# A change to a kernel

A Trainium2 kernel in raw Bass. Each change is traced through the code before it is run; then its result is given, and at the end why.

## The inputs

From the reference program:

~~~python
kernel_name = 'mk_gps_d1_gnn_r8_2ac593'
~~~

The reference program's inputs, by name, type and shape:

~~~text
x: float32 [1250, 512]
src: int32 [21250]
dst: int32 [21250]
L0_gnn_W1: float32 [512, 512]
L0_gnn_b1: float32 [512]
L0_gnn_W2: float32 [512, 512]
L0_gnn_b2: float32 [512]
L0_mix_Wq: float32 [512, 512]
L0_mix_Wkv: float32 [1024, 512]
L0_ffn_ln_scale: float32 [512]
L0_ffn_ln_bias: float32 [512]
L0_ffn_shared_in_w: float32 [2048, 512]
L0_ffn_shared_out_w: float32 [512, 1024]
L0_ffn_shared_out_b: float32 [512]
L0_ffn_expert_in_w: float32 [2048, 512]
L0_ffn_expert_out_weight: float32 [8, 512, 1024]
L0_ffn_expert_out_bias: float32 [8, 512]
L0_ffn_group_gate_w: float32 [2, 512]
L0_ffn_expert_gate_w: float32 [8, 512]
L0_ffn_group_bias: float32 [2]
L0_ffn_expert_bias: float32 [8]
~~~

## The kernel

This version passes the check below. Parts that the changes do not touch are left out, as marked.

~~~python
from contextlib import ExitStack
import numpy as np
import concourse.bass as bass
from concourse import mybir
F32 = mybir.dt.float32
F16 = mybir.dt.float16
I32 = mybir.dt.int32
U32 = mybir.dt.uint32
ALU = mybir.AluOpType
ACT = mybir.ActivationFunctionType
AX = mybir.AxisListType
N_NODES, D, HEADS, HID = 1250, 512, 8, 1024
N_EDGES = 21250
P = 125
T = N_NODES // P
KB = D // 128
HB = HID // 128
EXPERTS, GROUPS, PER_GROUP = 8, 2, 4
GATES = GROUPS + EXPERTS
CHUNKS = N_EDGES // P
HALF = CHUNKS // 2
RING = 4
COLS = [(0, 417), (417, 417), (834, 416)]
# ... lines 24 to 26 left out
JW = 32
U_WK, U_WV, U_WQ, U_W1, U_W2, U_EIN, U_SIN, U_SOUT, U_EXP = 0, 1, 2, 3, 4, 5, 9, 13, 15
N_UNITS = U_EXP + 2 * EXPERTS
LATE = 8
U_LATE = N_UNITS - LATE
SLOT_WK, SLOT_WV, SLOT_WQ, SLOT_W1, SLOT_W2 = 4, 5, 6, 14, 15
SLOT_EIN, SLOT_SIN, SLOT_SOUT, SLOT_LATE = 0, 4, 11, 16 - LATE
S_X = 2.0 ** 8
S_F = 2.0 ** 6
S_W = 2.0 ** 8
S_G = 2.0 ** -4
S_H = 2.0 ** 4
# ... lines 39 to 44 left out
        self.nc, self.at, self.end = nc, start, start + size
    def put(self, name, shape, dt):
        size = int(np.prod(shape[1:])) * (2 if dt == F16 else 4)
        t = self.nc.alloc_sbuf_tensor_at(name, list(shape), dt, offset=self.at, align_bytes=4)
        self.at += (size + 3) // 4 * 4
        assert self.at <= self.end, (name, self.at, self.end)
        return t
def gps_layer(nc, d, out, hid_dram):
    with ExitStack() as ctx:
        base = (nc.sbuf_base + 31) // 32 * 32
# ... lines 55 to 57 left out
        def slots(first, n=1):
            return region(base + first * slot_bytes, n * slot_bytes)
# ... lines 60 to 62 left out
        r_f = region(r_stage.end, T * D * 4)
        r_g = region(r_f.end, 20000)
        small = region(r_g.end, nc.sbuf_usable_end - r_g.end)
# ... lines 66 to 68 left out
        def again(r):
            return region(r.end - size_of[r], size_of[r])
        size_of = {r_f: T * D * 4, r_g: 20000}
        xn = r_f.put("xn", [P, 2, T, D], F16)
        xnT = r_g.put("xnT", [128, 2, KB, N_NODES], F16)
# ... lines 74 to 76 left out
        a_row = r.put("a_row", [P, WIDE + 1], F16)
        band = r.put("band", [P, N_NODES - P + WIDE + 1], F16)
        z1 = r.put("z1", [P, 2, D], F32)
# ... lines 80 to 85 stand in the diff
        dstf = r.put("dstf", [P, CHUNKS + 2], F32)
        dst2 = r.put("dst2", [HALF, 2, P], I32)
# ... lines 88 to 102 left out
        vbuf = r.put("vbuf", [P, 2, D], F32)
# ... lines 104 to 109 left out
        r1T = slots(8, 3).put("r1T", [128, 2, KB, N_NODES], F16)
        ebuf = region(*spare).put("ebuf", [128, 2, D], F32)
# ... lines 112 to 124 stand in the diff
        mask16 = r.put("mask16", [P, T, EXPERTS], F16)
        before = r.put("before", [P, T + 1, EXPERTS], F16)
        oh8 = r.put("oh8", [P, 2, T, EXPERTS], F32)
        tk = r.put("tk", [P, 8, 2 * T], F32)
# ... lines 129 to 141 stand in the diff
        h32_s = r.put("h32_s", [128, 2, 417], F32)
        acc = slots(13).put("acc", [P, 2, D], F32)
        hsh = slots(8, 3).put("hsh", [128, HB, N_NODES], F16)
# ... lines 145 to 149 left out
        heT = again(r_g).put("heT", [128, 2, 2, HB, 128], F16)
        ident = small.put("ident", [128, 128], F16)
# ... lines 152 to 160 stand in the diff
        tabs = small.put("tabs", [1, 32], I32)
        tabf = small.put("tabf", [1, 32], F32)
# ... lines 163 to 168 left out
        node_id = small.put("node_id", [P, T], F32)
        tlo = small.put("tlo", [T, 2], F32)
        pad_row = small.put("pad_row", [128, 1], F32)
        bias9 = small.put("bias9", [EXPERTS + 1, 2, D], F16)
        eidt = small.put("eidt", [1, JW], I32)
        gidx = small.put("gidx", [128, JW], U32)
        sidx = small.put("sidx", [128, JW], U32)
        wsl = small.put("wsl", [128, JW], F32)
        gcur = small.put("gcur", [128, 2], U32)
        scur = small.put("scur", [128, 2], U32)
        ps = ctx.enter_context(nc.psum_tensor("ps", [128, 8, 512], F32))
# ... lines 180 to 183 left out
        b2_in, hid_out, acc_out, pad_out = sem("b2_in"), sem("hid_out"), sem("acc_out"), sem("pad_out")
        const_ok, const2_ok = sem("const_ok"), sem("const2_ok")
        w_scaled = sem("w_scaled")
        w_hi, w_lo = sem("w_hi"), sem("w_lo")
# ... lines 188 to 193 left out
        a_copied, a_turned, adj_out = sem("a_copied"), sem("a_turned"), sem("adj_out")
# ... lines 195 to 197 left out
        xn_hi, xn_lo = sem("xn_hi"), sem("xn_lo")
        xcol_ps, xcol_out = sem("xcol_ps"), sem("xcol_out")
        k_ps, v_ps, k_act, k_done, v_done, kv_used = (
            sem("k_ps"), sem("v_ps"), sem("k_act"), sem("k_done"), sem("v_done"), sem("kv_used"))
# ... lines 202 to 207 left out
        w2_ps, x1_done, zt_ps, ft_act, f_hi, f_lo, gate_ps, lg_done = (
            sem("w2_ps"), sem("x1_done"), sem("zt_ps"), sem("ft_act"), sem("f_hi"), sem("f_lo"),
            sem("gate_ps"), sem("lg_done"))
        ei_ps, ei_sil, ei_mul, ei_hi, ei_lo = (
            sem("ei_ps"), sem("ei_sil"), sem("ei_mul"), sem("ei_hi"), sem("ei_lo"))
        rank_in, rank_ps, hots_ok, slot_ps, slots_ok, cnt_ps, cnt_ok, eid_ok = (
            sem("rank_in"), sem("rank_ps"), sem("hots_ok"), sem("slot_ps"), sem("slots_ok"),
            sem("cnt_ps"), sem("cnt_ok"), sem("eid_ok"))
        si_ps, si_sil, si_mul, si_hi, si_lo = (
            sem("si_ps"), sem("si_sil"), sem("si_mul"), sem("si_hi"), sem("si_lo"))
# ... lines 218 to 222 left out
        sel_ok, sel_exp, identf_ok = sem("sel_ok"), sem("sel_exp"), sem("identf_ok")
# ... lines 224 to 226 left out
        def tiles(eng, step, peeled=1):
            for i in range(peeled):
                step(i)
            with eng.Fori(peeled, T // 2) as i:
                step(i)
        first_units = [(U_WK, SLOT_WK), (U_WV, SLOT_WV), (U_WQ, SLOT_WQ), (U_W1, SLOT_W1), (U_W2, SLOT_W2)]
        def later(i, b, n=1):
            return not isinstance(i, int) or 2 * i + b >= n
# ... lines 235 to 259 left out
        def _(pool):
# ... lines 261 to 292 left out
            def nodes(i, last=False):
                for b in range(2):
                    t = 2 * i + b
                    if not (last and b == 1):
                        node_low(t + 1, 1 - b)
                    pool.wait_ge(k_act, t + 1)
                    pool.sem_inc(passed, 1)
                    pool.tensor_tensor(kbuf[:, b, :], ekey[:, b, :], kbuf[:, b, :], ALU.add).then_inc(k_done, 1)
                    pool.wait_ge(k_done, t + 1)
                    pool.sem_inc(passed, 1)
                    pool.tensor_tensor(ksum[:, :], ksum[:, :], kbuf[:, b, :], ALU.add).then_inc(ksum_c, 1)
                    if isinstance(i, int) and i < 2 and t >= 1:
                        low_part(*first_units[t + 1])
# ... lines 306 to 314 left out
            def add_att(i):
                for b in range(2):
                    t = 2 * i + b
                    pool.tensor_tensor(x_sb[:, t, :], x_sb[:, t, :], b2b[:, :], ALU.add).then_inc(att_added, 1)
# ... lines 319 to 324 left out
            def ein_low(i):
                for b in range(2):
                    for j in range(2):
                        n = 2 * (2 * i + b) + j
                        pool.wait_ge(ei_hi, n + 1)
                        pool.tensor_tensor(he[:, b, 1, j * 512:(j + 1) * 512], h32[:, j, :],
                                           he[:, b, 0, j * 512:(j + 1) * 512], ALU.subtract).then_inc(ei_lo, 1)
            tiles(pool, ein_low)
            pool.wait_ge(w2_ps, T)
            pool.iota(iop[:, :], [[1, 128]], base=0, channel_multiplier=0, **exact).then_inc(const2_ok, 1)
            def sin_low(u):
                for m2 in range(2):
                    for c, (at, w) in enumerate(COLS):
                        n = 3 * m2 + c
# ... lines 339 to 345 stand in the diff
            pool.memset(pad0[:, :], 0.0).then_inc(pad_ok, 1)
            pool.wait_ge(hid_out, 16 * T)
            pool.wait_ge(slots_ok, 1)
            def fetch(i, b):
                j = 2 * i + b
                pool.tensor_copy(gcur[:, b:b + 1], gidx[:, bass.ds(j, 1)]).then_inc(idx_ok, 1)
                pool.wait_ge(idx_ok, j + 1)
                pool.sem_inc(passed, 1)
                pool.indirect_dma_start(
                    out=got[:, b, :], out_offset=None, in_=hid_dram[:, :],
                    in_offset=bass.IndirectOffsetOnAxis(ap=gcur[:, b:b + 1], axis=0)).then_inc(got_ok[b], 16)
            def put(i, b):
                j = 2 * i + b
                pool.tensor_copy(scur[:, b:b + 1], sidx[:, bass.ds(j, 1)]).then_inc(idx2_ok, 1)
                pool.wait_ge(idx2_ok, j + 1)
                pool.wait_ge(y_ok, j + 1)
                if later(i, b):
                    pool.wait_ge(added, 16 * j)
                pool.sem_inc(passed, 1)
                pool.indirect_dma_start(
                    out=out[:, :], out_offset=bass.IndirectOffsetOnAxis(ap=scur[:, b:b + 1], axis=0),
                    in_=y[:, b, :], in_offset=None, compute_op=ALU.add).then_inc(added, 16)
# ... lines 368 to 385 left out
        def _(act):
            def split_hi(u, slot, half=None):
                half = u % 2 if half is None else half
                act.wait_ge(stage_in, 16 * (u + 1))
                act.activation(wslots[:, slot, 0, :], stage[:, half, :], ACT.Copy, scale=S_W).then_inc(w_hi, 1)
# ... lines 391 to 399 left out
            act.activation(bias9[:, 0, :], bias_in[:, :], ACT.Copy, scale=S_W).then_inc(bias_hi, 1)
            act.activation(b1s[:, :], b1[:, :], ACT.Copy, scale=S_G).then_inc(par_ok, 1)
            act.activation(lns[:, :, :], lnp[:, :, :], ACT.Copy, scale=S_F).then_inc(par_ok, 1)
# ... lines 403 to 405 left out
            def normal(t, b, reused):
                if reused:
                    act.wait_ge(xn_lo, t - 1)
                act.activation(z1[:, b, :], x_sb[:, t, :], ACT.Identity, scale=r1[:, 6, bass.ds(t, 1)],
# ... lines 410 to 415 stand in the diff
                    if not (last and b == 1):
                        normal(t + 1, 1 - b, later(i, b))
                    end = act.value_load(tabs[0:1, bass.ds(t + 1, 1)], min_val=1, max_val=T * (HALF + 1))
                    act.wait_ge(hot_used, end + RING)
                    if later(i, b):
# ... lines 421 to 430 stand in the diff
                        act.wait_ge(kv_used, t - 1)
                    act.activation(ekey[:, b, :], ps[0:P, 3, :], ACT.Relu,
                                   scale=-1 / (S_X * S_W)).then_inc(k_neg, 1)
# ... lines 434 to 451 stand in the diff
                nodes(i)
            nodes(T // 2 - 1, last=True)
            def queries(i):
                for m2 in range(2):
                    for c, (at, w) in enumerate(COLS):
                        n = 3 * m2 + c
                        bank = [0, 1, 2, 3, 6, 7][n]
# ... lines 459 to 461 left out
                        act.activation(ebuf[:, n % 2, 0:w], ps[:, bank, 0:w], ACT.Relu,
                                       scale=-1 / (S_X * S_W)).then_inc(q_neg, 1)
                        act.activation(qT[:, 2 * i + m2, at:at + w], ps[:, bank, 0:w], ACT.Relu,
                                       scale=1 / (S_X * S_W))
# ... lines 466 to 540 left out
            act.wait_ge(hid_out, 16 * (T - 2))
            store_hidden(T - 2, 0)
# ... lines 543 to 579 stand in the diff
                    t = 2 * i + b
                    act.wait_ge(so_done, t + 1)
                    act.dma_start(out[bass.ds(t * P, P), :], acc[:, b, :]).then_inc(acc_out, 16)
# ... lines 583 to 588 stand in the diff
                if later(i, b, 2):
                    act.wait_ge(ex_ps, j - 1)
                act.activation(heT[:, b, 0, :, :], ps16[:, 4 + 2 * b, :].rearrange("p (h n) -> p h n", h=HB),
                               ACT.Copy).then_inc(ht_hi, 1)
            def weighted(i, b):
# ... lines 594 to 597 left out
                act.activation(y[:, b, :], ps[:, b, :], ACT.Copy, scale=wsl[:, bass.ds(j, 1)]).then_inc(y_ok, 1)
# ... lines 599 to 612 left out
        def _(dve):
            steps = [0]
            def link(ins):
                steps[0] += 1
                ins.then_inc(dve_c, 1)
                dve.wait_ge(dve_c, steps[0])
            def split_lo(u, slot, half=None):
                half = u % 2 if half is None else half
                dve.wait_ge(w_hi, u + 1)
                dve.scalar_tensor_tensor(out=wslots[:, slot, 1, :], in0=stage[:, half, :], scalar=S_W,
                                         in1=wslots[:, slot, 0, :], op0=ALU.mult, op1=ALU.subtract)\
                   .then_inc(w_lo, 1)
# ... lines 625 to 789 left out
            def norm2(i):
                for b in range(2):
# ... lines 792 to 806 left out
                    dve.tensor_tensor(fT[:, 1, :, bass.ds(t * P, P)], ft[:, b, :, :],
                                      fT[:, 0, :, bass.ds(t * P, P)], ALU.subtract).then_inc(f_lo, 1)
                    if isinstance(i, int) and i == 0:
                        split_lo(U_SOUT + b, SLOT_SOUT + b)
            tiles(dve, norm2, peeled=2)
# ... lines 812 to 821 stand in the diff
                return ap.broadcast_to((P, T, n))
            pg = PER_GROUP
# ... lines 824 to 940 stand in the diff
                for b in range(2):
                    t = 2 * i + b
# ... lines 943 to 945 left out
                    dve.scalar_tensor_tensor(out=acc[:, b, :], in0=ps[0:P, 6 + b, :], scalar=1 / (S_H * S_W),
                                             in1=x_sb[:, t, :], op0=ALU.mult, op1=ALU.add).then_inc(so_done, 1)
# ... lines 948 to 967 left out
        def _(pe):
            def product(out_ap, left, right, blocks, start=True, stop=True):
                for k in range(blocks):
                    for lh, rh in ((0, 0), (0, 1), (1, 0)):
                        ins = pe.matmul(out_ap, left(lh, k), right(rh, k), start=start and k + lh + rh == 0,
                                        stop=stop and k == blocks - 1 and lh == 1)
                return ins
            def weight(slot, h, k, at=0, n=512):
                return wslots[:, slot, h, k * 512 + at:k * 512 + at + n] if isinstance(at, int) else \
                    wslots[:, slot, h, bass.ds(at + k * 512, n)]
# ... lines 978 to 985 left out
            def state(t, b, first):
                pe.wait_ge(k_done, t + 1)
                pe.wait_ge(v_done, t + 1)
                for a in range(KB):
                    ins = pe.matmul(ps[:, 5, a * 128:(a + 1) * 128], kbuf[:, b, a * 128:(a + 1) * 128],
# ... lines 991 to 997 stand in the diff
                        pe.wait_ge(a_copied, t)
                    for c in range(3):
                        at = N_NODES - P + c * 417
                        pe.matmul(ps[0:P, c, 0:417], ident[0:P, 0:P], band[:, bass.ds(at - t * P, 417)],
                                  start=True, stop=True)
                    first = pe.value_load(tabs[0:1, bass.ds(t, 1)], min_val=0, max_val=T * (HALF + 1))
                    end = pe.value_load(tabs[0:1, bass.ds(t + 1, 1)], min_val=1, max_val=T * (HALF + 1))
                    with pe.Fori(first, end) as v:
                        pe.wait_ge(hot_ready, v + 1)
                        for q in range(2):
                            place = (v % RING) * 2 + q
                            for c in range(3):
                                ins = pe.matmul(ps[0:P, c, 0:417], hot_dst[:, place, 0:P],
# ... lines 1011 to 1042 stand in the diff
                ins = pe.matmul(ps[:, 4, 2 * a:2 * a + 2], ksum[:, a * 128:(a + 1) * 128], onesf[0:P, :],
                                start=True, stop=True)
            ins.then_inc(ksum_ps, 1)
            pe.wait_ge(adj_out, T)
            pe.wait_ge(k_act, T)
            pe.wait_ge(v_done, T)
            pe.wait_ge(w_lo, U_WQ + 1)
# ... lines 1050 to 1117 left out
            def norm2(i):
                for b in range(2):
# ... lines 1120 to 1122 left out
                    product(ps[0:P, 4 + b, :], lambda h, k: r1T[:, h, k, bass.ds(t * P, P)],
                            lambda h, k: weight(SLOT_W2, h, k), KB).then_inc(w2_ps, 1)
                    if later(i, b):
                        gates(t - 1, 1 - b, later(i, b, 2))
                        ein(t - 1, later(i, b, 2))
                    turn2(t, b, later(i, b))
# ... lines 1129 to 1147 stand in the diff
                        if not first or n >= 3:
                            pe.wait_ge(si_mul, 6 * u + n - 2)
                        for half in range(2):
                            ins = product(
                                ps[:, 2 * c + half, 0:w],
                                lambda h, k: wslots[:, SLOT_SIN + u, h,
# ... lines 1154 to 1162 stand in the diff
                ins = pe.matmul(ps[0:EXPERTS, [6, 7, 0][t // 4], (t % 4) * P:(t % 4 + 1) * P], mask16[:, t, :],
                                ident[0:P, 0:P], start=True, stop=True)
            ins.then_inc(cnt_ps, 1)
            pe.wait_ge(cnt_ok, 3)
            pe.wait_ge(si_lo, 24)
            pe.wait_ge(w_lo, U_SOUT + 2)
# ... lines 1169 to 1256 left out
~~~

## The check

Each version is built for the chip and then run in the instruction-level simulator with its race detector on. The run must end, and the outputs must be finite and agree with the reference within bounds. A version can fail by a data race, a semaphore race, a deadlock, NaN or inf, wrong values, a read of memory that it has not written, or a refusal by the build. The simulator fills memory that was never written with NaN and refuses most reads of bytes that still belong to an earlier tile.

## Change 1, to the kernel above

~~~diff
--- before.py
+++ after.py
@@ -80,6 +80,8 @@
         ekey = r.put("ekey", [P, 2, D], F32)
         ksum = r.put("ksum", [P, D], F32)
         bias_in = r.put("bias_in", [EXPERTS + 1, D], F32)
+        b1 = r.put("b1", [128, KB], F32)
+        lnp = r.put("lnp", [128, 2, KB], F32)
         srci = r.put("srci", [P, CHUNKS], I32)
         dsti = r.put("dsti", [P, CHUNKS], I32)
         srcf = r.put("srcf", [P, CHUNKS + 2], F32)
@@ -112,13 +114,12 @@
         att = region(*spare).put("att", [P, 2, D], F32)
         rbuf = region(*spare).put("rbuf", [128, 2, 417], F32)
         adjT = region(r_q.end - 424, 3 * slot_bytes + 424).put("adjT", [P, T, N_NODES], F16)
-        fT = again(r_f).put("fT", [128, 2, KB, N_NODES], F16)
+        r = again(r_f)
+        fT = r.put("fT", [128, 2, KB, N_NODES], F16)
+        lg = r.put("lg", [P, T, GATES], F32)
         r = again(r_g)
         z2 = r.put("z2", [P, 2, D], F32)
         ft = r.put("ft", [128, 2, KB, P], F32)
-        hot_p = r.put("hot_p", [P, 2 * T, 128], F16)
-        hot_j = r.put("hot_j", [P, 2 * T, 4, JW], F16)
-        lg = r.put("lg", [P, T, GATES], F32)
         identf = r.put("identf", [128, 128], F32)
         r = region(*spare)
         cntT = r.put("cntT", [EXPERTS + 1, N_NODES], F16)
@@ -129,13 +130,15 @@
         r = slots(14)
         sil = r.put("sil", [P, 2, D], F32)
         h32 = r.put("h32", [P, 2, D], F32)
-        r = slots(8, 2)
+        r = slots(14, 2)
         rt = r.put("rt", [P, 12, T, EXPERTS], F32)
         iop = r.put("iop", [128, 128], F32)
         thr = r.put("thr", [P, JW + 1], F32)
         ge16 = r.put("ge16", [P, 2 * T, JW + 1], F16)
         c16 = r.put("c16", [P, 2 * T], F16)
         padw = r.put("padw", [128, JW], F32)
+        hot_p = r.put("hot_p", [P, 2 * T, 128], F16)
+        hot_j = r.put("hot_j", [P, 2 * T, 4, JW], F16)
         he = slots(13).put("he", [P, 2, 2, HID], F16)
         r = slots(13)
         sil_s = r.put("sil_s", [128, 2, 417], F32)
@@ -152,9 +155,7 @@
         tri = small.put("tri", [128, 128], F16)
         ones = small.put("ones", [128, 128], F16)
         onesf = small.put("onesf", [128, 2], F32)
-        b1 = small.put("b1", [128, KB], F32)
         b1s = small.put("b1s", [128, KB], F32)
-        lnp = small.put("lnp", [128, 2, KB], F32)
         lns = small.put("lns", [128, 2, KB], F32)
         gw = small.put("gw", [128, KB, GATES], F32)
         gb = small.put("gb", [P, GATES], F32)
@@ -339,7 +340,6 @@
                         pool.wait_ge(si_hi, 6 * u + n + 1)
                         pool.tensor_tensor(hsl[:, 2 * u + m2, at:at + w], h32_s[:, n % 2, 0:w],
                                            hsh[:, 2 * u + m2, at:at + w], ALU.subtract).then_inc(si_lo, 1)
-            pool.wait_ge(slots_ok, 1)
             with pool.Fori(0, 4) as u:
                 sin_low(u)
             pool.wait_ge(si_ps, 24)
@@ -410,6 +410,11 @@
                                bias=r1[:, 7, bass.ds(t, 1)]).then_inc(z1_ok, 1)
                 act.wait_ge(z1_ok, t + 1)
                 act.activation(xn[:, 0, t, :], z1[:, b, :], ACT.Copy).then_inc(xn_hi, 1)
+            def node_columns(t):
+                act.wait_ge(xcol_ps, t + 1)
+                act.activation(xnT[:, :, :, bass.ds(t * P, P)],
+                               ps[:, 6:8, 0:4 * P].rearrange("p a (k n) -> p a k n", k=KB),
+                               ACT.Copy).then_inc(xcol_out, 1)
             def nodes(i, last=False):
                 for b in range(2):
                     t = 2 * i + b
@@ -421,10 +426,6 @@
                         act.wait_ge(a_turned, t)
                     act.activation(a_row[:, 0:WIDE].rearrange("p (c w) -> p c w", c=3),
                                    ps[0:P, 0:3, 0:417], ACT.Copy).then_inc(a_copied, 1)
-                    act.wait_ge(xcol_ps, t + 1)
-                    act.activation(xnT[:, :, :, bass.ds(t * P, P)],
-                                   ps[:, 6:8, 0:4 * P].rearrange("p a (k n) -> p a k n", k=KB),
-                                   ACT.Copy).then_inc(xcol_out, 1)
                     act.wait_ge(k_ps, t + 1)
                     if later(i, b, 2):
                         act.wait_ge(ksum_c, t - 1)
@@ -434,18 +435,21 @@
                     act.activation(kbuf[:, b, :], ps[0:P, 3, :], ACT.Relu, scale=1 / (S_X * S_W))
                     act.wait_ge(k_neg, t + 1)
                     act.activation(ekey[:, b, :], ekey[:, b, :], ACT.Exp, scale=-1.0).then_inc(k_act, 1)
-                    act.wait_ge(v_ps, t + 1)
-                    act.activation(vbuf[:, b, :], ps[0:P, 4, :], ACT.Copy,
-                                   scale=1 / (S_X * S_W * N_NODES)).then_inc(v_done, 1)
                     act.wait_ge(a_turned, t + 1)
                     v = ps16[0:P, 6:8, 0:640].rearrange("p a (s c) -> p a s c", c=128)[:, :, :, 0:P]
                     o = adjT[:, :, bass.ds(t * P, P)].rearrange("p (a s) c -> p a s c", a=2)
                     act.activation(o, v, ACT.Copy).then_inc(adj_out, 1)
+                    act.wait_ge(v_ps, t + 1)
+                    act.activation(vbuf[:, b, :], ps[0:P, 4, :], ACT.Copy,
+                                   scale=1 / (S_X * S_W * N_NODES)).then_inc(v_done, 1)
+                    if not (last and b == 1):
+                        node_columns(t + 1)
                     if isinstance(i, int) and i < 2 and t >= 1:
                         scale_and_split_hi(*first_units[t + 1])
             scale_and_split_hi(*first_units[0])
             normal(0, 0, False)
             scale_and_split_hi(*first_units[1])
+            node_columns(0)
             nodes(0)
             nodes(1)
             with act.Fori(2, T // 2 - 1) as i:
@@ -543,37 +547,43 @@
             ein_high(T - 1, 1, 0)
             ein_silu(T - 1, 1, 1, True)
             ein_high(T - 1, 1, 1)
-            for u in range(2):
-                split_hi(U_EXP + u, u)
             store_hidden(T - 1, 1)
+            act.wait_ge(hid_out, 16 * T)
+            def expert_units(u, n):
+                for q in range(n):
+                    split_hi(2 * u + (U_EXP + q), 2 * u + q, (U_EXP + q) % 2)
+            def sin(u, m2, c):
+                at, w = COLS[c]
+                n = 3 * m2 + c
+                act.wait_ge(si_ps, 6 * u + n + 1)
+                if not isinstance(u, int) or u or n >= 2:
+                    act.wait_ge(si_mul, 6 * u + n - 1)
+                act.activation(sil_s[:, n % 2, 0:w], ps[:, 2 * c, 0:w], ACT.Silu,
+                               scale=1 / (S_F * S_W)).then_inc(si_sil, 1)
+                act.wait_ge(si_mul, 6 * u + n + 1)
+                act.activation(hsh[:, 2 * u + m2, at:at + w], h32_s[:, n % 2, 0:w], ACT.Copy).then_inc(si_hi, 1)
+            sin(0, 0, 0)
             act.wait_ge(sel_ok, 1)
             act.activation(rt[:, 2, :, 0:PER_GROUP], rt[:, 1, :, 0:PER_GROUP], ACT.Exp).then_inc(sel_exp, 1)
-            act.wait_ge(hid_out, 16 * T)
-            act.wait_ge(slots_ok, 1)
-            act.wait_ge(eid_ok, 1)
-            def sin(u, first):
-                split_hi(U_EXP + 2 + u, 2 + u)
-                for m2 in range(2):
-                    for c, (at, w) in enumerate(COLS):
-                        n = 3 * m2 + c
-                        act.wait_ge(si_ps, 6 * u + n + 1)
-                        if not first or n >= 2:
-                            act.wait_ge(si_mul, 6 * u + n - 1)
-                        act.activation(sil_s[:, n % 2, 0:w], ps[:, 2 * c, 0:w], ACT.Silu,
-                                       scale=1 / (S_F * S_W)).then_inc(si_sil, 1)
-                        act.wait_ge(si_mul, 6 * u + n + 1)
-                        act.activation(hsh[:, 2 * u + m2, at:at + w], h32_s[:, n % 2, 0:w], ACT.Copy)\
-                            .then_inc(si_hi, 1)
-            sin(0, True)
-            with act.Fori(1, 4) as u:
-                sin(u, False)
+            sin(0, 0, 1)
+            sin(0, 0, 2)
+            expert_units(0, 2)
+            for c in range(3):
+                sin(0, 1, c)
+            with act.Fori(1, 3) as u:
+                expert_units(u, 2)
+                for n in range(6):
+                    sin(u, n // 3, n % 3)
+            expert_units(3, 1)
+            for n in range(6):
+                sin(3, n // 3, n % 3)
             act.wait_ge(cnt_ps, 1)
             for g, n in ((0, 4), (1, 4), (2, 2)):
                 act.activation(cntT[0:EXPERTS, g * 500:g * 500 + n * P], ps[0:EXPERTS, [6, 7, 0][g], 0:n * P],
                                ACT.Copy, scale=S_H).then_inc(cnt_ok, 1)
             act.wait_ge(pad_ok, 1)
             act.dma_start(out[N_NODES:N_NODES + 128, :], pad0[:, :]).then_inc(pad_out, 16)
-            for u in range(6, 2 * EXPERTS - LATE):
+            for u in range(7, 2 * EXPERTS - LATE):
                 split_hi(U_EXP + u, u)
             def sout(i):
                 for b in range(2):
@@ -583,6 +593,7 @@
             with act.Fori(0, T // 2) as i:
                 sout(i)
             act.wait_ge(acc_out, 16 * T)
+            act.wait_ge(slots_ok, 1)
             def turned_hi(i, b):
                 j = 2 * i + b
                 act.wait_ge(tr_ps, j + 1)
@@ -812,10 +823,6 @@
             logits(T - 1)
             for j in range(2):
                 ein_product(T - 1, 1, j, True)
-            for u in range(2):
-                split_lo(U_EXP + u, u)
-            dve.wait_ge(const2_ok, 1)
-            dve.wait_ge(lg_done, T)
             def plane(k, n=EXPERTS):
                 return rt[:, k, :, 0:n]
             def wide(ap, n):
@@ -824,117 +831,151 @@
             in1st, in2nd, best = rt[:, 0, :, 0:1], rt[:, 0, :, 1:2], rt[:, 0, :, 2:3]
             second, total, inv = rt[:, 0, :, 3:4], rt[:, 0, :, 4:5], rt[:, 0, :, 5:6]
             c1, c2 = rt[:, 0, :, 6:7], rt[:, 0, :, 7:8]
-            link(dve.tensor_tensor(in2nd, lg[:, :, 1:2], lg[:, :, 0:1], ALU.is_gt))
-            link(dve.tensor_scalar(in1st, in2nd, -1.0, 1.0, ALU.mult, ALU.add))
-            link(dve.tensor_tensor(plane(3, pg), lg[:, :, 2:2 + pg], wide(in1st, pg), ALU.mult))
-            link(dve.tensor_tensor(plane(4, pg), lg[:, :, 2 + pg:2 + 2 * pg], wide(in2nd, pg), ALU.mult))
-            link(dve.tensor_tensor(plane(3, pg), plane(3, pg), plane(4, pg), ALU.add))
-            link(dve.tensor_reduce(best, plane(3, pg), AX.X, ALU.max))
-            dve.tensor_tensor(plane(1, pg), plane(3, pg), wide(best, pg), ALU.subtract).then_inc(sel_ok, 1)
-            link(dve.tensor_scalar(rt[:, 5, 0, 0:pg], iop[0:P, 0:pg], -1.0, float(pg), ALU.mult, ALU.add))
             rank4 = rt[:, 5, 0:1, 0:pg].broadcast_to((P, T, pg))
-            dve.wait_ge(sel_exp, 1)
-            link(dve.tensor_reduce(total, plane(2, pg), AX.X, ALU.add))
-            link(dve.reciprocal(inv, total))
-            link(dve.tensor_tensor(plane(2, pg), plane(2, pg), wide(inv, pg), ALU.mult))
+            slot_f, j_f, p_f, lo_f = tk[:, 0, :], tk[:, 1, :], tk[:, 2, :], tk[:, 3, :]
             def choose(probs, value, hot):
                 link(dve.tensor_reduce(value, probs, AX.X, ALU.max))
                 link(dve.tensor_tensor(hot, probs, wide(value, pg), ALU.is_equal))
                 link(dve.tensor_tensor(hot, hot, rank4, ALU.mult))
                 link(dve.tensor_reduce(total, hot, AX.X, ALU.max))
                 link(dve.tensor_tensor(hot, hot, wide(total, pg), ALU.is_equal))
-            choose(plane(2, pg), best, plane(3, pg))
-            link(dve.scalar_tensor_tensor(out=plane(6, pg), in0=plane(3, pg), scalar=-2.0, in1=plane(2, pg),
-                                          op0=ALU.mult, op1=ALU.add))
-            choose(plane(6, pg), second, plane(4, pg))
-            link(dve.tensor_tensor(total, best, second, ALU.add))
-            link(dve.tensor_scalar(total, total, 1e-8, None, ALU.add))
-            link(dve.reciprocal(inv, total))
-            link(dve.tensor_tensor(c1, best, inv, ALU.mult))
-            link(dve.tensor_tensor(c2, second, inv, ALU.mult))
-            for k in range(2):
-                dve.tensor_tensor(oh8[:, k, :, 0:pg], plane(3 + k, pg), wide(in1st, pg), ALU.mult)
-                link(dve.tensor_tensor(oh8[:, k, :, pg:], plane(3 + k, pg), wide(in2nd, pg), ALU.mult))
-            link(dve.tensor_tensor(mask16[:, :, :], oh8[:, 0, :, :], oh8[:, 1, :, :], ALU.add))
-            link(dve.memset(before[:, 0, :], 0.0))
-            for t in range(T):
-                link(dve.tensor_tensor(before[:, t + 1, :], before[:, t, :], mask16[:, t, :], ALU.add))
-            dve.nop().then_inc(rank_in, 1)
-            dve.memset(cntT[:, :], S_H)
-            link(dve.tensor_scalar(thr[:, :], iop[0:P, 0:JW + 1], 128.0, None, ALU.mult))
-            dve.nop().then_inc(const2_ok, 1)
-            dve.wait_ge(rank_ps, 1)
-            taken = rt[:, 7, :, :].rearrange("p t e -> p (t e)").rearrange("p (e k) -> p e k", e=EXPERTS)
-            link(dve.tensor_tensor(
-                taken, ps[0:P, 6, 128:136].rearrange("p (e k) -> p e k", k=1).broadcast_to((P, EXPERTS, T)),
-                thr[:, 0:T].rearrange("p (e k) -> p e k", e=1).broadcast_to((P, EXPERTS, T)), ALU.is_gt))
-            n_e, incl, start_e, ones8 = rt[:, 8, 0, :], rt[:, 8, 1, :], rt[:, 8, 2, :], rt[:, 8, 3, :]
-            link(dve.tensor_reduce(n_e, taken, AX.X, ALU.add))
-            link(dve.tensor_scalar(n_e, n_e, 1.0, None, ALU.max))
-            link(dve.memset(ones8, 1.0))
-            link(dve.tensor_tensor_scan(incl, ones8, n_e, 0.0, ALU.mult, ALU.add))
-            link(dve.tensor_tensor(start_e, incl, n_e, ALU.subtract))
-            eids = rt[0:1, 10:12, :, :].rearrange("p a t e -> p (a t e)")
-            hits = ge16[0:1, 0:8, :].rearrange("p a b -> p (a b)")[:, 0:JW * (EXPERTS - 1)]\
-                .rearrange("p (j e) -> p j e", j=JW)
-            link(dve.tensor_tensor(
-                hits, rt[0:1, 8, 2:3, 1:EXPERTS].broadcast_to((1, JW, EXPERTS - 1)),
-                iop[0:1, 0:JW].rearrange("p (j e) -> p j e", e=1).broadcast_to((1, JW, EXPERTS - 1)), ALU.is_le))
-            link(dve.tensor_reduce(eids[:, 0:JW], hits, AX.X, ALU.add))
-            dve.tensor_copy(eidt[:, :], eids[:, 0:JW]).then_inc(eid_ok, 1)
-            link(dve.tensor_scalar(rt[:, 8, 4, :], start_e, 128.0, None, ALU.mult))
-            link(dve.tensor_tensor(plane(6), ps[0:P, 6, 0:T * EXPERTS].rearrange("p (t e) -> p t e", t=T),
-                                   rt[:, 8, 4:5, :].broadcast_to((P, T, EXPERTS)), ALU.add))
-            slot_f, j_f, p_f, lo_f = tk[:, 0, :], tk[:, 1, :], tk[:, 2, :], tk[:, 3, :]
-            for k in range(2):
-                link(dve.tensor_tensor(plane(7), oh8[:, k, :, :], plane(6), ALU.mult))
-                link(dve.tensor_reduce(slot_f[:, k * T:(k + 1) * T], plane(7), AX.X, ALU.add))
-            link(dve.tensor_tensor(ge16[:, :, :],
-                                   slot_f.rearrange("p (n j) -> p n j", j=1).broadcast_to((P, 2 * T, JW + 1)),
-                                   thr[:, :].rearrange("p (n j) -> p n j", n=1).broadcast_to((P, 2 * T, JW + 1)),
-                                   ALU.is_ge))
-            link(dve.tensor_reduce(j_f, ge16[:, :, 1:], AX.X, ALU.add))
-            link(dve.scalar_tensor_tensor(out=p_f, in0=j_f, scalar=-128.0, in1=slot_f, op0=ALU.mult, op1=ALU.add))
-            dve.tensor_tensor(hot_p[:, :, :],
-                              iop[0:P, :].rearrange("p (n j) -> p n j", n=1).broadcast_to((P, 2 * T, 128)),
-                              p_f.rearrange("p (n j) -> p n j", j=1).broadcast_to((P, 2 * T, 128)), ALU.is_equal)
-            link(dve.tensor_tensor(hot_j[:, :, 3, :], ge16[:, :, 0:JW], ge16[:, :, 1:], ALU.subtract))
-            link(dve.tensor_copy(tk[:, 4, 0:T].rearrange("p (t o) -> p t o", o=1), c1))
-            link(dve.tensor_copy(tk[:, 4, T:2 * T].rearrange("p (t o) -> p t o", o=1), c2))
-            link(dve.tensor_copy(c16[:, :], tk[:, 4, :]))
-            link(dve.tensor_tensor(lo_f, tk[:, 4, :], c16[:, :], ALU.subtract))
-            def spread(ap):
-                return ap.rearrange("p (n j) -> p n j", j=1).broadcast_to((P, 2 * T, JW))
-            for k in range(2):
-                half = slice(k * T, (k + 1) * T)
-                dve.tensor_tensor(hot_j[:, half, 0, :], hot_j[:, half, 3, :],
-                                  node_id[:, :].rearrange("p (n j) -> p n j", j=1).broadcast_to((P, T, JW)), ALU.mult)
-            dve.tensor_tensor(hot_j[:, :, 1, :], hot_j[:, :, 3, :], spread(c16[:, :]), ALU.mult)
-            dve.tensor_tensor(hot_j[:, :, 2, :], hot_j[:, :, 3, :], spread(lo_f), ALU.mult).then_inc(hots_ok, 1)
-            dve.wait_ge(slot_ps, 1)
-            node_s, whi_s, wlo_s, full_s = (ps[:, 7, JW * k:JW * (k + 1)] for k in range(4))
-            dve.tensor_copy(gidx[:, :], node_s)
-            link(dve.tensor_scalar(wsl[:, :], wlo_s, 1 / (S_H * S_W), None, ALU.mult))
-            link(dve.scalar_tensor_tensor(out=wsl[:, :], in0=whi_s, scalar=1 / (S_H * S_W), in1=wsl[:, :],
-                                          op0=ALU.mult, op1=ALU.add))
-            link(dve.tensor_scalar(padw[:, 0:JW], full_s, -1.0, 1.0, ALU.mult, ALU.add))
-            dve.scalar_tensor_tensor(out=sidx[:, :], in0=padw[:, 0:JW], scalar=pad_row[:, :], in1=node_s,
-                                     op0=ALU.mult, op1=ALU.add).then_inc(slots_ok, 1)
-            def sin(u, first):
-                split_lo(U_EXP + 2 + u, 2 + u)
-                for m2 in range(2):
-                    for c, (at, w) in enumerate(COLS):
-                        n = 3 * m2 + c
-                        dve.wait_ge(si_sil, 6 * u + n + 1)
-                        if not first or n >= 2:
-                            dve.wait_ge(si_lo, 6 * u + n - 1)
-                        dve.scalar_tensor_tensor(out=h32_s[:, n % 2, 0:w], in0=ps[:, 2 * c + 1, 0:w],
-                                                 scalar=S_H / (S_F * S_W), in1=sil_s[:, n % 2, 0:w],
-                                                 op0=ALU.mult, op1=ALU.mult).then_inc(si_mul, 1)
-            sin(0, True)
-            with dve.Fori(1, 4) as u:
-                sin(u, False)
-            for u in range(6, 2 * EXPERTS - LATE):
+            def choose_group():
+                dve.wait_ge(const2_ok, 1)
+                dve.wait_ge(lg_done, T)
+                link(dve.tensor_tensor(in2nd, lg[:, :, 1:2], lg[:, :, 0:1], ALU.is_gt))
+                link(dve.tensor_scalar(in1st, in2nd, -1.0, 1.0, ALU.mult, ALU.add))
+                link(dve.tensor_tensor(plane(3, pg), lg[:, :, 2:2 + pg], wide(in1st, pg), ALU.mult))
+                link(dve.tensor_tensor(plane(4, pg), lg[:, :, 2 + pg:2 + 2 * pg], wide(in2nd, pg), ALU.mult))
+                link(dve.tensor_tensor(plane(3, pg), plane(3, pg), plane(4, pg), ALU.add))
+                link(dve.tensor_reduce(best, plane(3, pg), AX.X, ALU.max))
+                dve.tensor_tensor(plane(1, pg), plane(3, pg), wide(best, pg), ALU.subtract).then_inc(sel_ok, 1)
+            def choose_experts():
+                link(dve.tensor_scalar(rt[:, 5, 0, 0:pg], iop[0:P, 0:pg], -1.0, float(pg), ALU.mult, ALU.add))
+                dve.wait_ge(sel_exp, 1)
+                link(dve.tensor_reduce(total, plane(2, pg), AX.X, ALU.add))
+                link(dve.reciprocal(inv, total))
+                link(dve.tensor_tensor(plane(2, pg), plane(2, pg), wide(inv, pg), ALU.mult))
+                choose(plane(2, pg), best, plane(3, pg))
+                link(dve.scalar_tensor_tensor(out=plane(6, pg), in0=plane(3, pg), scalar=-2.0, in1=plane(2, pg),
+                                              op0=ALU.mult, op1=ALU.add))
+                choose(plane(6, pg), second, plane(4, pg))
+                link(dve.tensor_tensor(total, best, second, ALU.add))
+                link(dve.tensor_scalar(total, total, 1e-8, None, ALU.add))
+                link(dve.reciprocal(inv, total))
+                link(dve.tensor_tensor(c1, best, inv, ALU.mult))
+                link(dve.tensor_tensor(c2, second, inv, ALU.mult))
+                for k in range(2):
+                    dve.tensor_tensor(oh8[:, k, :, 0:pg], plane(3 + k, pg), wide(in1st, pg), ALU.mult)
+                    link(dve.tensor_tensor(oh8[:, k, :, pg:], plane(3 + k, pg), wide(in2nd, pg), ALU.mult))
+                link(dve.tensor_tensor(mask16[:, :, :], oh8[:, 0, :, :], oh8[:, 1, :, :], ALU.add))
+            def count_choices():
+                link(dve.memset(before[:, 0, :], 0.0))
+                for t in range(T):
+                    link(dve.tensor_tensor(before[:, t + 1, :], before[:, t, :], mask16[:, t, :], ALU.add))
+                dve.nop().then_inc(rank_in, 1)
+                dve.memset(cntT[:, :], S_H)
+                link(dve.tensor_scalar(thr[:, :], iop[0:P, 0:JW + 1], 128.0, None, ALU.mult))
+                dve.nop().then_inc(const2_ok, 1)
+            def place_choices():
+                dve.wait_ge(rank_ps, 1)
+                taken = rt[:, 7, :, :].rearrange("p t e -> p (t e)").rearrange("p (e k) -> p e k", e=EXPERTS)
+                link(dve.tensor_tensor(
+                    taken, ps[0:P, 6, 128:136].rearrange("p (e k) -> p e k", k=1).broadcast_to((P, EXPERTS, T)),
+                    thr[:, 0:T].rearrange("p (e k) -> p e k", e=1).broadcast_to((P, EXPERTS, T)), ALU.is_gt))
+                n_e, incl, start_e, ones8 = rt[:, 8, 0, :], rt[:, 8, 1, :], rt[:, 8, 2, :], rt[:, 8, 3, :]
+                link(dve.tensor_reduce(n_e, taken, AX.X, ALU.add))
+                link(dve.tensor_scalar(n_e, n_e, 1.0, None, ALU.max))
+                link(dve.memset(ones8, 1.0))
+                link(dve.tensor_tensor_scan(incl, ones8, n_e, 0.0, ALU.mult, ALU.add))
+                link(dve.tensor_tensor(start_e, incl, n_e, ALU.subtract))
+                eids = rt[0:1, 10:12, :, :].rearrange("p a t e -> p (a t e)")
+                hits = ge16[0:1, 0:8, :].rearrange("p a b -> p (a b)")[:, 0:JW * (EXPERTS - 1)]\
+                    .rearrange("p (j e) -> p j e", j=JW)
+                link(dve.tensor_tensor(
+                    hits, rt[0:1, 8, 2:3, 1:EXPERTS].broadcast_to((1, JW, EXPERTS - 1)),
+                    iop[0:1, 0:JW].rearrange("p (j e) -> p j e", e=1).broadcast_to((1, JW, EXPERTS - 1)), ALU.is_le))
+                link(dve.tensor_reduce(eids[:, 0:JW], hits, AX.X, ALU.add))
+                dve.tensor_copy(eidt[:, :], eids[:, 0:JW]).then_inc(eid_ok, 1)
+                link(dve.tensor_scalar(rt[:, 8, 4, :], start_e, 128.0, None, ALU.mult))
+                link(dve.tensor_tensor(plane(6), ps[0:P, 6, 0:T * EXPERTS].rearrange("p (t e) -> p t e", t=T),
+                                       rt[:, 8, 4:5, :].broadcast_to((P, T, EXPERTS)), ALU.add))
+                for k in range(2):
+                    link(dve.tensor_tensor(plane(7), oh8[:, k, :, :], plane(6), ALU.mult))
+                    link(dve.tensor_reduce(slot_f[:, k * T:(k + 1) * T], plane(7), AX.X, ALU.add))
+            def slot_rows():
+                link(dve.tensor_tensor(ge16[:, :, :],
+                                       slot_f.rearrange("p (n j) -> p n j", j=1).broadcast_to((P, 2 * T, JW + 1)),
+                                       thr[:, :].rearrange("p (n j) -> p n j", n=1).broadcast_to((P, 2 * T, JW + 1)),
+                                       ALU.is_ge))
+                link(dve.tensor_reduce(j_f, ge16[:, :, 1:], AX.X, ALU.add))
+                link(dve.scalar_tensor_tensor(out=p_f, in0=j_f, scalar=-128.0, in1=slot_f, op0=ALU.mult, op1=ALU.add))
+                dve.tensor_tensor(hot_p[:, :, :],
+                                  iop[0:P, :].rearrange("p (n j) -> p n j", n=1).broadcast_to((P, 2 * T, 128)),
+                                  p_f.rearrange("p (n j) -> p n j", j=1).broadcast_to((P, 2 * T, 128)), ALU.is_equal)
+            def slot_columns():
+                link(dve.tensor_tensor(hot_j[:, :, 3, :], ge16[:, :, 0:JW], ge16[:, :, 1:], ALU.subtract))
+                link(dve.tensor_copy(tk[:, 4, 0:T].rearrange("p (t o) -> p t o", o=1), c1))
+                link(dve.tensor_copy(tk[:, 4, T:2 * T].rearrange("p (t o) -> p t o", o=1), c2))
+                link(dve.tensor_copy(c16[:, :], tk[:, 4, :]))
+                link(dve.tensor_tensor(lo_f, tk[:, 4, :], c16[:, :], ALU.subtract))
+                def spread(ap):
+                    return ap.rearrange("p (n j) -> p n j", j=1).broadcast_to((P, 2 * T, JW))
+                for k in range(2):
+                    half = slice(k * T, (k + 1) * T)
+                    dve.tensor_tensor(hot_j[:, half, 0, :], hot_j[:, half, 3, :],
+                                      node_id[:, :].rearrange("p (n j) -> p n j", j=1).broadcast_to((P, T, JW)), ALU.mult)
+                dve.tensor_tensor(hot_j[:, :, 1, :], hot_j[:, :, 3, :], spread(c16[:, :]), ALU.mult)
+                dve.tensor_tensor(hot_j[:, :, 2, :], hot_j[:, :, 3, :], spread(lo_f), ALU.mult).then_inc(hots_ok, 1)
+            def slot_tables():
+                dve.wait_ge(slot_ps, 1)
+                node_s, whi_s, wlo_s, full_s = (ps[:, 7, JW * k:JW * (k + 1)] for k in range(4))
+                dve.tensor_copy(gidx[:, :], node_s)
+                link(dve.tensor_scalar(wsl[:, :], wlo_s, 1 / (S_H * S_W), None, ALU.mult))
+                link(dve.scalar_tensor_tensor(out=wsl[:, :], in0=whi_s, scalar=1 / (S_H * S_W), in1=wsl[:, :],
+                                              op0=ALU.mult, op1=ALU.add))
+                link(dve.tensor_scalar(padw[:, 0:JW], full_s, -1.0, 1.0, ALU.mult, ALU.add))
+                dve.scalar_tensor_tensor(out=sidx[:, :], in0=padw[:, 0:JW], scalar=pad_row[:, :], in1=node_s,
+                                         op0=ALU.mult, op1=ALU.add).then_inc(slots_ok, 1)
+            def expert_units(u, n):
+                for q in range(n):
+                    split_lo(2 * u + (U_EXP + q), 2 * u + q, (U_EXP + q) % 2)
+            def sin(u, m2, c):
+                at, w = COLS[c]
+                n = 3 * m2 + c
+                dve.wait_ge(si_sil, 6 * u + n + 1)
+                if not isinstance(u, int) or u or n >= 2:
+                    dve.wait_ge(si_lo, 6 * u + n - 1)
+                dve.scalar_tensor_tensor(out=h32_s[:, n % 2, 0:w], in0=ps[:, 2 * c + 1, 0:w],
+                                         scalar=S_H / (S_F * S_W), in1=sil_s[:, n % 2, 0:w],
+                                         op0=ALU.mult, op1=ALU.mult).then_inc(si_mul, 1)
+            sin(0, 0, 0)
+            choose_group()
+            sin(0, 0, 1)
+            choose_experts()
+            sin(0, 0, 2)
+            expert_units(0, 2)
+            sin(0, 1, 0)
+            count_choices()
+            sin(0, 1, 1)
+            sin(0, 1, 2)
+            expert_units(1, 2)
+            sin(1, 0, 0)
+            place_choices()
+            sin(1, 0, 1)
+            slot_rows()
+            sin(1, 0, 2)
+            slot_columns()
+            for c in range(3):
+                sin(1, 1, c)
+            expert_units(2, 2)
+            sin(2, 0, 0)
+            slot_tables()
+            for n in range(1, 6):
+                sin(2, n // 3, n % 3)
+            expert_units(3, 1)
+            for n in range(6):
+                sin(3, n // 3, n % 3)
+            for u in range(7, 2 * EXPERTS - LATE):
                 split_lo(U_EXP + u, u)
             dve.wait_ge(si_lo, 24)
             def sout(i):
@@ -991,7 +1032,16 @@
                                     vbuf[:, b, a * 128:(a + 1) * 128], start=first and a == 0, stop=True,
                                     skip_group_check=True)
                 ins.then_inc(kv_used, 1)
-            def nodes(i):
+            def node_columns(t, first=False):
+                pe.wait_ge(xn_lo, t + 1)
+                if not first:
+                    pe.wait_ge(adj_out, t)
+                for h in range(2):
+                    for k in range(KB):
+                        ins = pe.matmul(ps[:, 6 + h, k * P:(k + 1) * P], xn[:, h, t, k * 128:(k + 1) * 128],
+                                        ident[0:P, 0:P], start=True, stop=True)
+                ins.then_inc(xcol_ps, 1)
+            def nodes(i, last=False):
                 for b in range(2):
                     t = 2 * i + b
                     if later(i, b):
@@ -1011,32 +1061,35 @@
                                                 hot_src[:, place, c * 417:(c + 1) * 417], start=False, stop=True,
                                                 skip_group_check=True)
                         ins.then_inc(hot_used, 1)
-                    pe.wait_ge(xn_lo, t + 1)
+                    pe.wait_ge(xcol_out, t + 1)
                     if later(i, b):
-                        pe.wait_ge(adj_out, t)
-                    for h in range(2):
-                        for k in range(KB):
-                            ins = pe.matmul(ps[:, 6 + h, k * P:(k + 1) * P], xn[:, h, t, k * 128:(k + 1) * 128],
-                                            ident[0:P, 0:P], start=True, stop=True)
-                    ins.then_inc(xcol_ps, 1)
-                    if later(i, b):
-                        state(t - 1, 1 - b, isinstance(i, int) and t == 1)
-                    pe.wait_ge(xcol_out, t + 1)
-                    for bank, s, done, free in ((3, SLOT_WK, k_ps, k_act), (4, SLOT_WV, v_ps, v_done)):
-                        if not later(i, b):
-                            pe.wait_ge(w_lo, (U_WK if s == SLOT_WK else U_WV) + 1)
-                        else:
-                            pe.wait_ge(free, t)
-                        product(ps[0:P, bank, :], lambda h, k: xnT[:, h, k, bass.ds(t * P, P)],
-                                lambda h, k: weight(s, h, k), KB).then_inc(done, 1)
+                        pe.wait_ge(k_act, t)
+                    else:
+                        pe.wait_ge(w_lo, U_WK + 1)
+                    product(ps[0:P, 3, :], lambda h, k: xnT[:, h, k, bass.ds(t * P, P)],
+                            lambda h, k: weight(SLOT_WK, h, k), KB).then_inc(k_ps, 1)
                     pe.wait_ge(a_copied, t + 1)
                     for s in range(T):
                         ins = pe.transpose(ps16[0:P, 6 + s // 5, (s % 5) * 128:(s % 5) * 128 + P],
                                            a_row[:, s * P:(s + 1) * P], ident[0:P, 0:P])
                     ins.then_inc(a_turned, 1)
+                    if later(i, b):
+                        pe.wait_ge(v_done, t)
+                    else:
+                        pe.wait_ge(w_lo, U_WV + 1)
+                    product(ps[0:P, 4, :], lambda h, k: xnT[:, h, k, bass.ds(t * P, P)],
+                            lambda h, k: weight(SLOT_WV, h, k), KB).then_inc(v_ps, 1)
+                    if later(i, b):
+                        state(t - 1, 1 - b, isinstance(i, int) and t == 1)
+                    if not (last and b == 1):
+                        node_columns(t + 1)
             pe.wait_ge(const_ok, 17)
             pe.sem_inc(hot_used, RING)
-            tiles(pe, nodes)
+            node_columns(0, first=True)
+            nodes(0)
+            with pe.Fori(1, T // 2 - 1) as i:
+                nodes(i)
+            nodes(T // 2 - 1, last=True)
             state(T - 1, 1, False)
             pe.wait_ge(ksum_c, T)
             for a in range(KB):
@@ -1129,19 +1182,9 @@
             tiles(pe, norm2, peeled=2)
             gates(T - 1, 1, True)
             ein(T - 1, True)
+            pe.wait_ge(w_lo, U_SIN + 4)
             pe.wait_ge(ei_mul, 2 * T)
-            pe.wait_ge(rank_in, 1)
-            pe.matmul(ps[0:P, 6, 0:T * EXPERTS], ones[0:P, 0:P], before[:, 0:T, :], start=True, stop=False)
-            pe.matmul(ps[0:P, 6, 0:T * EXPERTS], tri[0:P, 0:P], mask16[:, :, :], start=False, stop=True)
-            pe.matmul(ps[0:P, 6, 128:128 + EXPERTS], ones[0:P, 0:P], before[:, T, :], start=True, stop=True)\
-              .then_inc(rank_ps, 1)
-            pe.wait_ge(hots_ok, 1)
-            for n in range(2 * T):
-                ins = pe.matmul(ps[:, 7, 0:4 * JW], hot_p[:, n, :], hot_j[:, n, :, :], start=n == 0,
-                                stop=n == 2 * T - 1)
-            ins.then_inc(slot_ps, 1)
-            pe.wait_ge(w_lo, U_SIN + 4)
-            def sin(u, first):
+            def sin(u, first=False):
                 for m2 in range(2):
                     for c, (at, w) in enumerate(COLS):
                         n = 3 * m2 + c
@@ -1154,9 +1197,20 @@
                                                     ((m2 * 2 + half) * KB + k) * 128:((m2 * 2 + half) * KB + k + 1) * 128],
                                 lambda h, k: fT[:, h, k, at:at + w], KB)
                         ins.then_inc(si_ps, 1)
-            sin(0, True)
-            with pe.Fori(1, 4) as u:
-                sin(u, False)
+            sin(0, first=True)
+            pe.wait_ge(rank_in, 1)
+            pe.matmul(ps[0:P, 6, 0:T * EXPERTS], ones[0:P, 0:P], before[:, 0:T, :], start=True, stop=False)
+            pe.matmul(ps[0:P, 6, 0:T * EXPERTS], tri[0:P, 0:P], mask16[:, :, :], start=False, stop=True)
+            pe.matmul(ps[0:P, 6, 128:128 + EXPERTS], ones[0:P, 0:P], before[:, T, :], start=True, stop=True)\
+              .then_inc(rank_ps, 1)
+            sin(1)
+            pe.wait_ge(hots_ok, 1)
+            for n in range(2 * T):
+                ins = pe.matmul(ps[:, 7, 0:4 * JW], hot_p[:, n, :], hot_j[:, n, :, :], start=n == 0,
+                                stop=n == 2 * T - 1)
+            ins.then_inc(slot_ps, 1)
+            with pe.Fori(2, 4) as u:
+                sin(u)
             pe.wait_ge(slots_ok, 1)
             pe.wait_ge(si_mul, 24)
             for t in range(T):
~~~

### Trace

1. The hunks, in order.
 - `b1`, `lnp` move from `small` into the early region `r`; later buffers there shift by 48 bytes.
 - `lg` moves from `r_g` to behind `fT` in `r_f`; `hot_p`, `hot_j` leave `r_g`.
 - `rt`, `iop`, `thr`, `ge16`, `c16`, `padw`, `hot_p`, `hot_j` now sit in `slots(14, 2)`.
 - Pool drops `wait_ge(slots_ok, 1)` before `sin_low`.
 - ACT: `node_columns(t + 1)` goes to the end of a tile, and `adj_out` comes before `v_done`. Expert splits are interleaved with `sin`; the `slots_ok`/`eid_ok` waits go, and a `slots_ok` wait comes after `acc_out`.
 - DVE: routing is cut into functions placed between `sin` steps.
 - PE: `node_columns` runs one tile ahead (banks 6, 7), K and V are split, `state` comes after V. `sin(0)` comes before the rank matmuls and `sin(1)` before the slot matmuls.

2. Space. `adjT` needs 10·1250·2 = 25000 = 3·8192 + 424, which gives a slot of 8192 bytes. Slots 14 and 15 hold 16384. The sum is `rt` 3840, `iop` 512 (4352), `thr` 132 (4484), `ge16` 1320 (5804), `c16` 40 (5844), `padw` 128 (5972), `hot_p` 5120 (11092), `hot_j` 5120 (16212). It fits with 172 spare. In `r_f`, 20480 ≥ `fT` 20000 + `lg` 400. The size of `r` is in left-out lines; growth there is 48 bytes.

3. Does `iop` (bytes 3840 to 4352 of slot 14) overwrite live `sil` (0 to 4096) or `h32` (4096 to 8192)? Pool writes it after its own `tiles(pool, ein_low)`, which waits `ei_hi` up to 20. `ei_hi` 20 follows the last DVE multiply, so `sil` has been read. Pool's own `h32` reads precede on the same partitions, and each Q7 core takes its share of instructions in order. DVE first writes `rt` after `dve.wait_ge(const2_ok, 1)`. Slot 15 holds W2, and `pool.wait_ge(w2_ps, T)` covers it. Closed.

4. Does `lg` collide in `r_f`? `fT` already replaces `xn` during norm2, and `lg` is written from gates computed from `ft`. Its reader `choose_group` waits `lg_done` T, early in the `sin` phase while `fT` is live. No printed overlap.

5. `b1`, `lnp`: the printed reads are the ACT copies to `b1s` and `lns`, right after the `bias_in` copy, which already lives in `r`. Loads and later overlays of `r` are left out; nothing printed reads the two afterwards.

6. Is Pool's dropped wait needed? The wait before writing `hsl` fits buffers that shared its bytes; the place of `hsl` is left out, presumably `r_g`. `hot_p`, `hot_j` and `lg` have left `r_g`. What stays (`z2`, `ft`, `identf`) is consumed by norm2. `sin_low` waits `si_hi` 1, which follows `si_ps` 1, and matmuls complete in program order per the Trainium skill's TensorE page, so the turns have finished. `hsh` in slots 8 to 10 is safe from `r1T` reads by the same chain, and `rt` no longer lies there.

7. Node loop, tile 0. PE `node_columns(0, first=True)` waits `xn_lo` 1 and then raises `xcol_ps` 1. ACT did `normal(0, 0, False)` before its `node_columns(0)`, so no printed cycle exists. PE now waits for `xn_lo` before taking hots; could the statistics in `r1` come after hots that fill the ring? That DVE code is left out. `hot_used` gets `RING` before this wait, and Pool's printed `nodes` makes no hots. No fault is shown.

8. Tile t = 4. PE: bands wait `a_copied` 4, then hots, `xcol_out` 5, `k_act` 4, `k_ps` 5, `a_copied` 5, turns, `a_turned` 5, `v_done` 4, `v_ps` 5, `state(3)`, then `node_columns(5)` waits `xn_lo` 6 and `adj_out` 5. ACT: `normal(5)`, `a_copied` 5, `k_ps` 5, `k_act` 5, `a_turned` 5, `adj_out` 5, `v_ps` 5, `v_done` 5, `xcol_ps` 6, `xcol_out` 6. Each wait meets an earlier increment. Banks 6 and 7: turns follow `xcol_out` 5, the next columns follow `adj_out` 5.

9. `kbuf` and `vbuf` reuse at t = 4: ACT waits `kv_used` 3, which is `state(2)`, run in PE tile 3 after V. That state needs `v_done` 3 and `k_done` 3, both older. Last tile: `nodes(T // 2 - 1, last=True)` skips columns 10 on both engines, and `state(T - 1, 1, False)` waits `v_done` 10, so the `ksum` matmuls on bank 4 follow the last V read. PE covers i = 0, 1 to 3, 4.

10. May PE's `sin(0)` write banks 0 to 5 so early? It waits `ei_mul` 20. DVE runs `logits(T - 1)` before the last `ein_product`, so on that FIFO the gate reads precede; the ein multiplies cover their ACT partner reads. Slot 13: ACT waits `hid_out` 16·T before `sil_s`, and DVE's `h32_s` waits `si_sil`. Closed.

11. Cycles in `sin`. ACT `sin(0,0,0)` gets `si_mul` 1 from DVE, which then gives `sel_ok`; ACT gives `sel_exp` before `si_sil` 2. DVE takes `si_sil` 2, then `choose_experts` finds `sel_exp` done. Both then do `sin(0,0,2)` and units 15, 16. PE n = 5 needs `si_mul` 3. `rank_in` comes after `sin(0,1,0)`, needing `si_ps` 4 only. `rank_ps` precedes PE `sin(1)`, and `place_choices` comes after `sin(1,0,0)`. PE's last wait in `sin(1)` is `si_mul` 9, met at `sin(1,0,2)`; `hots_ok` follows it. `slot_ps` precedes PE `sin(2)`, and `slot_tables` follows `sin(2,0,0)`. No cycle.

12. Expert slots. Units 15 + 2u + q go to slots 2u + q, half (15 + q) % 2. u = 1: units 17, 18 in slots 2, 3. u = 2: slots 4, 5, which are SIN weights 0, 1, after ACT saw `si_ps` 12. u = 3: slot 6 after `si_ps` 18; slot 7, unit 22, after 24. The order of `w_hi` and `w_lo` is unbroken: 15 to 22. ACT and DVE place the units at the same points, so stage halves are freed in time.

13. PSUM for routing: rank in bank 6, slots in bank 7, while `sin` uses 0 to 5. The counts reuse 6, 7, 0 after PE waits `slots_ok` and `si_mul` 24. Closed by those waits.

14. Dropped `eid_ok` on ACT: `eidt` is copied before `slots_ok` on DVE's strict FIFO, with linked instructions between. ACT waits `slots_ok` after `acc_out`, ahead of `wsl` reads and any late weight into slots 14 and 15; late code is partly left out. `const2_ok` rises to 2 only after DVE waited 1, so its increments are ordered.

15. No fault is found. The riskiest new access is Pool's `iop` over `sil` and `h32`, closed by the `ei_hi` waits inside `ein_low`. The residue is in left-out lines: the size of `r`, the place of `hsl`, DVE's order before the hots. The forecast is a pass.

Verdict before the run: it passes the check (chance of passing: 80 in 100).

### Result

The version failed with a data race.

~~~text
RaceCondition: Single-core race (core 0)
WRITE(iop_104) without proper synchronization with prior op READ(h32_102) which is Pool instruction #96, but this WRITE is only synchronized with Pool instructions through #95.
Prior Instruction I-425 :  PL TensorTensor wait:S[ei_hi]>=R[Pool_tmp_422] out=[dt.float16@he_111_set+3072:[[4096, 125], [1, 512]]] in=[dt.float32@h32_102_set:[[1024, 125], [1, 512]], dt.float16@he_111_set+2048:[[4096, 125], [1, 512]]] op=AluOpType.subtract  update:S[ei_lo]++1
Current Instruction I-433 :  PL Iota wait:S[w2_ps]>=10 out=[dt.float32@iop_104_set:[[128, 128], [1, 128]]] pattern=[[1, 128]] base=0 channel_multiplier=0  update:S[const2_ok]++1
~~~

## Why change 1 failed

Another version passed the same check. Against the failing version:

~~~diff
--- before.py
+++ after.py
@@ -331,7 +331,7 @@
                         pool.tensor_tensor(he[:, b, 1, j * 512:(j + 1) * 512], h32[:, j, :],
                                            he[:, b, 0, j * 512:(j + 1) * 512], ALU.subtract).then_inc(ei_lo, 1)
             tiles(pool, ein_low)
-            pool.wait_ge(w2_ps, T)
+            pool.wait_ge(ei_lo, 2 * T)
             pool.iota(iop[:, :], [[1, 128]], base=0, channel_multiplier=0, **exact).then_inc(const2_ok, 1)
             def sin_low(u):
                 for m2 in range(2):
@@ -842,6 +842,8 @@
             def choose_group():
                 dve.wait_ge(const2_ok, 1)
                 dve.wait_ge(lg_done, T)
+                dve.wait_ge(ei_mul, 2 * T)
+                dve.wait_ge(w2_ps, T)
                 link(dve.tensor_tensor(in2nd, lg[:, :, 1:2], lg[:, :, 0:1], ALU.is_gt))
                 link(dve.tensor_scalar(in1st, in2nd, -1.0, 1.0, ALU.mult, ALU.add))
                 link(dve.tensor_tensor(plane(3, pg), lg[:, :, 2:2 + pg], wide(in1st, pg), ALU.mult))
~~~

Change 1 moves `rt` and `iop` from `slots(8, 2)` to `slots(14, 2)`. `rt` takes 12·10·8·4 = 3840 bytes, so `iop` covers bytes 3840 to 4352 of slot 14. `sil` covers 0 to 4096 and `h32` 4096 to 8192, so `iop` shares 256 bytes with the j = 0 half of `h32`.

The message's prior op writes `he` at +3072 (b = 1, low half, j = 0): the next-to-last subtract of `ein_low`, reading that half. Before `pool.iota(iop[:, :], ...)` Pool waits only `ei_hi` up to 20 and `pool.wait_ge(w2_ps, T)`. Neither follows that subtract's own `ei_lo`. Likely `ei_hi` 20 implies only `ei_lo` 18, through the reuse of `h32`, matching "through #95".

The deciding rule comes from the message: Pool program order does not count as synchronization. Waiting `ei_lo` for `2 * T` supplies the order. DVE's `w2_ps` and `ei_mul` waits look redundant after `const2_ok`.

On a chip only the checker objects: both operands start at partition 0, so each core rewrites bytes it read itself, and the Trainium skill's GPSIMD page says a core starts the next instruction after finishing its share. Not run.

In the passing kernel `iop` shared no byte with `h32`.

The trace in hindsight. Step 3 went wrong. It found the exact overlap, then closed it with "Pool's own `h32` reads precede on the same partitions, and each Q7 core takes its share of instructions in order". That may hold on the chip, but the forecast concerns a race detector, and it was assumed without checking that the detector accepts queue order on Pool. The printed code pointed the other way: Pool follows its own `k_done` increment with `pool.wait_ge(k_done, t + 1)`, and follows `idx_ok` with a wait, so in both places same-engine order is bought with a semaphore. The test to make was which wait before `iota` implies `ei_lo` 19; no printed one does.

Step 15 named the right pair as the riskiest and repeated "closed by the `ei_hi` waits", though `ei_hi` counts ACT's casts, which come before Pool's subtracts. The byte sums of step 2 hold on recount. No second fault was named.

To carry over. When a buffer is moved onto bytes that the same Pool queue reads just before, look for a wait that implies that read's own completion increment (here `ei_lo`), or an explicit drain; a wait that only its inputs are ready, or queue order, does not satisfy this checker.
